# A change to a kernel

A Trainium2 kernel in raw Bass. Each change is traced through the code before it is run; then its result is given, and at the end why.

## The inputs

From the reference program:

~~~python
kernel_name = 'mk_seq_postln_d2_jaxref_r8_1966e7'
~~~

The reference program's inputs, by name, type and shape:

~~~text
L0_attn_x: float32 [16, 256, 128]
L0_attn_wq: float32 [128, 128]
L0_attn_wk: float32 [128, 128]
L0_attn_wv: float32 [128, 128]
L0_attn_wo: float32 [128, 128]
L0_ffn_Wfc_s: float32 [128, 512]
L0_ffn_bfc_s: float32 [512]
L0_ffn_Wproj_s: float32 [512, 128]
L0_ffn_bproj_s: float32 [128]
L0_ffn_Wr: float32 [128, 8]
L0_ffn_Wfc: float32 [8, 128, 512]
L0_ffn_bfc: float32 [8, 512]
L0_ffn_Wproj: float32 [8, 512, 128]
L0_ffn_bproj: float32 [8, 128]
L1_attn_Wq: float32 [128, 1024]
L1_attn_bq: float32 [1024]
L1_attn_Wk: float32 [128, 1024]
L1_attn_bk: float32 [1024]
L1_attn_Wv: float32 [128, 1024]
L1_attn_bv: float32 [1024]
L1_attn_Wo: float32 [1024, 128]
L1_attn_bo: float32 [128]
L1_ffn_ln_gamma: float32 [128]
L1_ffn_ln_beta: float32 [128]
L1_ffn_fc1_q: int32 [128, 512]
L1_ffn_fc1_scales: float32 [1, 512]
L1_ffn_fc1_bias: float32 [512]
L1_ffn_fc2_q: int32 [512, 128]
L1_ffn_fc2_scales: float32 [4, 128]
L1_ffn_fc2_bias: float32 [128]
~~~

## The kernel

This version passes the check below. Parts that the changes do not touch are left out, as marked.

~~~python
from contextlib import ExitStack
import numpy as np
import concourse.bass as bass
from concourse import mybir
F32 = mybir.dt.float32
BF16 = mybir.dt.bfloat16
F16 = mybir.dt.float16
U32 = mybir.dt.uint32
F32R = mybir.dt.float32r
I32 = mybir.dt.int32
ALU = mybir.AluOpType
ACT = mybir.ActivationFunctionType
AX = mybir.AxisListType
P = 128
D = 128
B, S = 16, 256
N = B * S
NT = N // P
TPB = S // P
H0, DK0 = 16, 8
NS = 3
SLOTS = 6
KST = SLOTS * DK0
ROW = H0 * S
VW = 32
NE, HID = 8, 512
EXP = NE + 1
HC = HID // P
# ... lines 29 to 34 left out
UNITS = 12
# ... lines 36 to 45 left out
PER = ROUTED // CHUNKS
ARENA2 = -(-(6 * NT * NE + 9 * NT + NT * NE // 2 + 2 * NE * (NT + 1) + 4 * NE + 2 * NT * NE + 4 * ROUTED
             + TCOLS * 7 + 2 * TCOLS + NE * NT) // 64) * 64
class Batch:
    def __init__(self, quad, rem, of=4, total=B):
        self.quad, self.rem, self.of, self.total = quad, rem, of, total
    def plus(self, k):
        r = self.rem + k
        return Batch(self.quad + r // self.of, r % self.of, self.of, self.total)
    def count(self, per, k=0):
        return self.quad * (self.of * per) + (self.rem * per + k)
    def fixed(self):
        return isinstance(self.quad, int)
    def index(self):
        return self.of * self.quad + self.rem if self.fixed() else None
    def valid(self):
        return not self.fixed() or 0 <= self.index() < self.total
def over_blocks(eng, step, tail=True):
    step(0)
    with eng.Fori(1, NBLK) as n:
        step(n)
    if tail:
        step(NBLK)
def has(n):
    return not isinstance(n, int) or 0 <= n < NBLK
def wait(eng, sem, value):
    if not isinstance(value, int) or value > 0:
        eng.wait_ge(sem, value)
def over_sequences(eng, first, step, end=B + 1):
    for b in range(first, 2):
        step(Batch(b // 4, b % 4))
    loops = (B - 4) // 4
    with eng.Fori(0, loops) as i:
        for r in range(4):
            step(Batch(i, 2 + r).plus(0))
# ... lines 81 to 86 stand in the diff
    loops = (B - AHEAD - 2) // 4
    with eng.Fori(0, loops) as i:
        for r in range(4):
            step(Batch(i, 2 + r).plus(0))
    for b in range(2 + 4 * loops, B):
        step(Batch(b // 4, b % 4))
# ... lines 93 to 98 stand in the diff
    loops = (NBLK - 4) // 2
    with eng.Fori(0, loops) as i:
        for k in range(2, 4):
            step(Batch(i, 0, 2, NBLK).plus(k))
    for n in range(2 + 2 * loops, NBLK + 1):
        step(block4(n))
def block4(n):
    return Batch(n // 2, n % 2, 2, NBLK)
def expert(k):
    return (k + 1) % EXP
def build(nc, t):
    ctx = ExitStack()
    with ctx:
        def sb(name, shape, dt=F32):
            return ctx.enter_context(nc.sbuf_tensor(name, shape, dt))
        def sem(name):
            return ctx.enter_context(nc.semaphore(name))
        bank = [ctx.enter_context(nc.psum_tensor(f"bank{i}", [P, 512], F32)) for i in range(8)]
        X = sb("X", [P, NT, D])
        XT = sb("XT", [P, N])
        b1 = sb("b1", [P, EXP, HC])
        def part(s):
            return parts[:, s:2 * NS - s:2 * NS - 1 - 2 * s, :]
        wqkvf = sb("wqkvf", [P, 3 * H1 * DH1])
        wq, wk, wv = (wqkvf[:, i * H1 * DH1:(i + 1) * H1 * DH1] for i in range(3))
        brow = wqkvf[:, 0:BIAS // 2].bitcast(BF16)
        wo = sb("wo", [P, 8, D])
        bq = sb("bq", [P, 8])
        bk = sb("bk", [P, 8])
        bv = sb("bv", [P, H1 * DH1])
        bo = sb("bo", [P, D])
        lead = sb("lead", [P, 6 * D + 2 * S])
        a0 = lead[:, 0:6 * D].rearrange("p (k d) -> p k d", d=D)
        rope = lead[:, 6 * D:].rearrange("p (k t) -> p k t", k=2)
        yg = lead[:, 0:4 * TPB * D].rearrange("p (r k d) -> p r k d", r=2, d=D)
# ... lines 134 to 153 left out
        def carve(arena):
            at = [0]
            def piece(words, dt=F32):
                at[0] += words
                ap = arena[:, at[0] - words:at[0]]
                return ap if dt is F32 else ap.bitcast(dt)
# ... lines 160 to 214 left out
        beat = sb("beat", [P, UNITS + 1])
        xn = sb("xn", [P, TBK, D])
        with ExitStack() as stage1:
# ... lines 218 to 220 left out
            ET = sb1("ET", [P, UNITS, 512])
            w1 = sb1("w1", [P, EXP, HID])
        with ExitStack() as stage2:
# ... lines 224 to 227 left out
            w1_coarse = sb2("w1_coarse", [P, EXP, HID], F32R)
            xsT = sb2("xsT", [P, 2, 2, P], F32R)
            spare = sb2("spare", [P, 8192 + UNITS * 512 - ARENA2 - 2 * BLK - EXP * HID - 4 * P])
            w1_fine = sb2("w1_fine", [P, EXP, HID], F32R)
            w2 = sb2("w2", [P, EXP, HC, D])
        w1p = (w1_coarse, w1_fine)
        arenaA3 = sb("arenaA3", [P, 8192])
        ET3 = sb("ET3", [P, UNITS, 512])
# ... lines 236 to 246 left out
        before = piece2(NE * (NT + 1)).rearrange("p (e n) -> p e n", e=NE)
        fill, tend, tbase, sbase = (piece2(NE) for _ in range(4))
        more = piece2(NE * NT).rearrange("p (e n) -> p e n", e=NE)
        place = piece2(NT * NE).rearrange("p (n e) -> p n e", e=NE)
        slotf = piece2(ROUTED)
        part_i = piece2(ROUTED, I32)
        tile_f, lane_f = piece2(ROUTED), piece2(ROUTED)
        past = piece2(TCOLS * 7).rearrange("p (t e) -> p t e", e=7)
        tabf = piece2(TCOLS)
        iota_t, iota_l = moec[:, 0:TCOLS], moec[:, TCOLS:TCOLS + P]
        full = moec[:, TCOLS + P:TCOLS + P + NT]
        ident = moec[:, TCOLS + P + NT:TCOLS + P + 2 * NT]
        keepm = moec[:, TCOLS + P + 2 * NT:]
        pieceH = carve(arenaB)
        hidS = pieceH(2 * HC * BLK).rearrange("p (r c t) -> p r c t", r=2, c=HC)
        hidt = pieceH(2 * HID).rearrange("p (r n) -> p r n", r=2)
        hidT = pieceH(2 * HID).rearrange("p (r n) -> p r n", r=2)
        pieceS = carve(spare)
        at_tile = pieceS(ROUTED * TCOLS // 2, F16).rearrange("p (k t) -> p k t", k=ROUTED)
        xs = pieceS(4 * D).rearrange("p (r d) -> p r d", r=4)
        ys = pieceS(3 * D).rearrange("p (r d) -> p r d", r=3)
        at_lane = arenaC[:, :].bitcast(F16).rearrange("p (k t) -> p k t", k=ROUTED)
        QK = arenaA3[:, :].rearrange("p (r k c t) -> p r k c t", r=2, k=2, c=8)
        stack = arenaA[:, :].bitcast(BF16).rearrange("p (r k h t) -> p r k h t", r=4, k=2, h=8)
        piece4 = carve(arenaA3)
        hT = piece4(2 * BLK).rearrange("p (r t) -> p r t", r=2)
        yT = piece4(2 * HC * BLK).rearrange("p (r c t) -> p r c t", r=2, c=HC)
        xn2 = piece4(BLK).rearrange("p (t d) -> p t d", d=D)
        base4 = piece4(2 * BLK).rearrange("p (r t d) -> p r t d", r=2, d=D)
        yo = piece4(BLK).rearrange("p (t d) -> p t d", d=D)
        half_bias = piece4(D)
        scr = nc.dram_tensor("scr", (2, 2 * NS, DK0, H0, S), BF16).ap()
        maxscr = nc.dram_tensor("maxscr", (2, NS, H0, S), BF16).ap()
        bscr = nc.dram_tensor("bscr", (NS, BIAS), BF16).ap()
        x1 = nc.dram_tensor("x1", (N, D), F32).ap()
        y1 = nc.dram_tensor("y1", (TILES * P, D), F32).ap()
        a0_in = sem("a0_in")
# ... lines 284 to 290 stand in the diff
        w4_in = sem("w4_in")
        consts = sem("consts")
        proj_done = sem("proj_done")
        vp_done = sem("vp_done")
        rope_read = sem("rope_read")
        rope_step = sem("rope_step")
        part1 = sem("part1")
        part_step = sem("part_step")
        scr_out = sem("scr_out")
        stack_in = [sem(f"stack_in{i}") for i in range(4)]
        max_out = sem("max_out")
        max_in = [sem(f"max_in{i}") for i in range(4)]
        v_copied = sem("v_copied")
        max_ready = sem("max_ready")
        max_taken = sem("max_taken")
        nm_step = sem("nm_step")
        nmt_ready = sem("nmt_ready")
        nmt_copied = sem("nmt_copied")
        sc_ready = sem("sc_ready")
        exp_done = sem("exp_done")
        sel_done = sem("sel_done")
        av_ready = sem("av_ready")
        rden_done = sem("rden_done")
        att_done = sem("att_done")
        av_copied = sem("av_copied")
        avT_ready = sem("avT_ready")
        attT_ready = sem("attT_ready")
        attT_copied = sem("attT_copied")
        wo_ready = sem("wo_ready")
        ln_step = sem("ln_step")
        rstd_step = sem("rstd_step")
        xn_done = sem("xn_done")
        xn_kept = sem("xn_kept")
        xT_ready = sem("xT_ready")
        xT_copied = sem("xT_copied")
# ... lines 326 to 401 left out
        def _(sp):
            def load_block(now):
                b = now.plus(AHEAD + 2)
                if now.fixed() and now.index() < 0:
                    wait(sp, vp_done, b.index() - 3)
                else:
                    sp.wait_ge(sc_ready, now.count(UNITS, UNITS))
# ... lines 409 to 411 left out
                src = t["xT"][:, at:at + S] if b.fixed() else t["xT"][:, bass.ds(at, S)]
                sp.dma_start(xb[:, b.rem, :], src).then_inc(xb_in[b.rem], 16)
            sp.dma_start(a0[:, :, :], t["a0"]).then_inc(a0_in, 16)
            load_block(Batch(-2, 2))
            sp.dma_start(rope[:, :, :], t["rope"]).then_inc(rope_in, 16)
            load_block(Batch(-2, 3))
            for dst, name in ((wr, "wr"), (rank, "rank")):
                sp.dma_start(dst[:, :], t[name]).then_inc(wr_in, 16)
            sp.dma_start(brem[:, 0, :], t["ball"]).then_inc(wr_in, 16)
            for dst, name in ((identb, "identb"), (maskb, "maskb"), (identf, "identf")):
                sp.dma_start(dst[:, :], t[name]).then_inc(w_in, 16)
            for lo in (0, 64):
                sp.dma_start(stack[lo + KST:lo + KST + NS, :, 1, :, :].rearrange("p r h t -> p r (h t)"),
                             t["ones"]).then_inc(w_in, 16)
            def step(b):
                nxt, n = b.plus(1), b.plus(AHEAD)
                if nxt.valid():
                    slot = nxt.rem % 2
                    sp.wait_ge(nmt_copied, nxt.count(1, 1))
                    sp.dma_start(maxscr[slot].rearrange("s h t -> (s h) t"),
                                 nmt[0:NS * H0, slot, :]).then_inc(max_out, 16)
                    sp.wait_ge(max_out, nxt.count(16, 16))
                    for q in range(2):
                        row = 64 * q + KST
                        sp.dma_start(stack[row:row + NS, nxt.rem, 0, :, :].rearrange("p (g h) t -> p g (h t)", g=2),
                                     maxscr[slot].rearrange("s (g q h) t -> q s g (h t)", g=2, q=2)[q]
                                     ).then_inc(max_in[nxt.rem], 16)
                if n.valid():
                    slot = n.rem % 2
                    sp.wait_ge(part_step, n.count(3, 3))
                    sp.dma_start(scr[slot].rearrange("i d h t -> (d h) i t"), parts[:, :, :]).then_inc(scr_out, 16)
                    load_block(b)
                    sp.wait_ge(scr_out, n.count(16, 16))
                    for q in range(2):
                        row = 64 * q
                        for m in (3, 2, 1):
                            src = bass.AP(scr.tensor, slot * 2 * NS * DK0 * ROW + q * ROW // 2,
                                          [[ROW, m * DK0], [(2 * NS - m) * DK0 * ROW, 2], [1, ROW // 2]])
# ... lines 450 to 457 stand in the diff
            sp.dma_start(wo[:, :, :], t["wo"].rearrange("(c p) n -> p c n", p=P)).then_inc(w3_in, 16)
            for dst, name in ((bv, "bv"), (bo, "bo"), (fb2, "fb2")):
                sp.dma_start(dst[:, :], t[name].partition_broadcast(P)).then_inc(w3_in, 16)
            sp.dma_start(sumb[:, :, :], t["sumb"]).then_inc(bias_in, 16)
            sp.dma_start(moec[:, :], t["moec"]).then_inc(bias_in, 16)
            sp.wait_ge(bpart_step, 5)
            sp.dma_start(bscr.rearrange("s (p n) -> p s n", p=P), bparts[:, :, :]).then_inc(bscr_out, 16)
            sp.wait_ge(bscr_out, 16)
            sp.dma_start(brow[0:NS, :], bscr).then_inc(brow_in, 16)
            sp.wait_ge(xn_kept, B)
            for q in range(4):
                at = q * (NT // 4)
                sp.dma_start(x1.rearrange("(n p) d -> p n d", p=P)[:, at:at + NT // 4, :],
                             X[:, at:at + NT // 4, :]).then_inc(x1_out[q], 16)
            sp.wait_ge(idx_ready, 1)
            sp.dma_start(fq[:, 0, :], t["fc1_q"]).then_inc(fq_in, 16)
            sp.dma_start(fq[:, 1, :].rearrange("p (c n) -> p c n", c=HC),
                         t["fc2_q"].rearrange("(c p) n -> p c n", p=P)).then_inc(fq_in, 16)
            sp.dma_start(fs[:, 0, :], t["fc1_scales"].partition_broadcast(P)).then_inc(fq_in, 16)
            sp.dma_start(fs[:, 1, :], t["fc2_scales"].partition_broadcast(P)).then_inc(fq_in, 16)
            for k in range(TILES):
                sp.wait_ge(y_done, k + 1)
                sp.dma_start(y1[k * P:(k + 1) * P, :], ys[:, k % 3, :]).then_inc(y_out[k % 3], 16)
            sp.wait_ge(t_down, TILES)
            for dst, name in ((wq, "wq"), (wk, "wk"), (wv, "wv")):
                sp.dma_start(dst, t[name]).then_inc(w3_in, 16)
            sp.dma_start(spread, t["spread"]).then_inc(spread_in, 16)
            def store(n):
                if has(n):
                    sp.wait_ge(xo_done, n + 1)
                    out = t["out"].rearrange("(n p) d -> p n d", p=P)
                    out = out[:, n * TBK:(n + 1) * TBK, :] if isinstance(n, int) else out[:, bass.ds(n * TBK, TBK), :]
                    sp.dma_start(out, xn[:, :, :]).then_inc(out_done, 16)
            over_blocks(sp, store)
            sp.wait_ge(out_done, NBLK * 16)
        @block.tensor
        def _(pe):
            def head_rows(h, rows):
                g, r = divmod(h, HG)
                lo = 64 * (g % 2)
                return slice(lo, lo + rows), (g // 2) * HG + r
            def project(b):
                x = xb[:, b.rem, :]
                if b.fixed():
                    wait(pe, v_copied, b.count(1, -1))
                    wait(pe, rope_read, b.count(2, 0))
                pe.wait_ge(xb_in[b.rem], b.quad * 16 + 16)
                wait(pe, nmt_copied, b.count(1, -2))
                nc.tensor.matmul(bank[6][:, 0:S], a0[:, 0, :], x, start=True, stop=True)
                nc.tensor.matmul(bank[6][:, S:2 * S], a0[:, 1, :], x, start=True, stop=True).then_inc(proj_done, 1)
                wait(pe, attT_copied, b.count(1, -5))
                nc.tensor.matmul(bank[7][:, 0:S], a0[:, 2, :], x, start=True, stop=True)
                nc.tensor.matmul(bank[7][:, S:2 * S], a0[:, 3, :], x, start=True, stop=True).then_inc(proj_done, 1)
            def project_values(b):
                x = xb[:, b.rem, :]
                pe.wait_ge(rope_read, b.plus(1).count(2, 1) if b.plus(1).valid() else 2 * B)
                if not b.plus(1).valid():
                    pe.wait_ge(nmt_copied, b.count(1, -1))
                for i in range(TPB):
                    last = nc.tensor.matmul(bank[6][:, i * D:(i + 1) * D], x[:, i * P:(i + 1) * P], a0[:, 4, :],
# ... lines 518 to 528 stand in the diff
                    heads = range(4 * g, 4 * g + 4) if u == 0 else range(4 * g + 2 * u - 2, 4 * g + 2 * u)
                    pair.append(heads)
                keys = P if u == 0 else S
                q0 = 0 if u == 0 else P
# ... lines 533 to 548 stand in the diff
                    g, u = paired(2 * p + side)
                    heads = range(4 * g, 4 * g + 4) if u == 2 else range(4 * g + 2 * u, 4 * g + 2 * u + 2)
                    pair.append(heads)
                k0 = P if u == 2 else 0
                n_q = S - k0
                for n in range(len(heads)):
                    for side in range(2):
                        rows, hp = head_rows(pair[side][n], KST + NS)
                        last = nc.tensor.matmul(bank[side][:, n * n_q:(n + 1) * n_q],
                                                stack[rows, b.rem, 1, hp, k0:k0 + P], stack[rows, b.rem, 0, hp, k0:S],
                                                start=(n == 0), stop=True, skip_group_check=True)
                        if n == len(heads) - 1:
                            last.then_inc(sc_ready, 1)
            def weigh_values(b, g):
                pe.wait_ge(sel_done, b.count(UNITS, 6 * (g // 2) + 5 + g % 2))
                if g == 0:
                    pe.wait_ge(v_copied, b.count(1, 1))
                if g % 2 == 0:
                    wait(pe, av_copied, b.count(2, g // 2 - 1))
                out = bank[4 + g // 2][:, (g % 2) * S:(g % 2 + 1) * S]
                v = V0[:, b.rem]
                for r in range(HG):
                    h = HG * g + r
                    q = slice(VW * r, VW * (r + 1))
                    nc.tensor.matmul(out[q, :], v[:, 0, h, :], ET[:, 3 * g + r // 2, (r % 2) * S:(r % 2 + 1) * S],
                                     start=(g % 2 == 0), stop=False, skip_group_check=True)
                for r in range(HG):
                    h = HG * g + r
                    q = slice(VW * r, VW * (r + 1))
                    last = nc.tensor.matmul(out[q, P:S], v[:, 1, h, :], ET[:, 3 * g + 2, r * P:(r + 1) * P],
                                            start=False, stop=True, skip_group_check=True)
                last.then_inc(av_ready, 1)
            def transpose_values(b, a):
                pe.wait_ge(av_copied, b.count(2, a + 1))
                if a == 0:
# ... lines 584 to 594 left out
            def transpose_max(b):
                pe.wait_ge(nm_step, b.count(4, 4))
                wait(pe, ln_step, b.count(5, -14))
                if b.fixed():
                    wait(pe, v_copied, min(b.index() + 2, B))
# ... lines 600 to 625 left out
            def route(first, end):
                if first == 0:
                    pe.wait_ge(wr_in, 48)
                    pe.wait_ge(max_taken, B * UNITS)
                pe.wait_ge(xT_copied, -(-end // TPB))
                for i in range(first, end):
# ... lines 632 to 634 left out
            def step(b):
                now, nxt, nxt2, prev, prev2 = b, b.plus(1), b.plus(2), b.plus(-1), b.plus(-2)
                values, n = b.plus(AHEAD - 1), b.plus(AHEAD)
                for p in range(UNITS // 2):
# ... lines 639 to 669 left out
                    if b.fixed() and b.index() == B - 1:
                        early = NT - 4 * TPB
                        route(early * p // 6, early * (p + 1) // 6)
# ... lines 673 to 686 left out
            pe.wait_ge(exp_done, B * UNITS)
# ... lines 688 to 701 left out
            def shared_down(n):
# ... lines 703 to 706 left out
                for i in range(TBK):
# ... lines 708 to 710 left out
                    for c in range(HC):
                        last = nc.tensor.matmul(out, hidS[:, n % 2, c, i * P:(i + 1) * P], w2[:, NE, c, :],
# ... lines 713 to 732 left out
            def expert_up(k):
# ... lines 734 to 737 left out
                nc.tensor.matmul(out, ones_b[:, :], brow[:, bass.ds(e * HID, HID)], start=True, stop=False)
                for n, (v, u) in enumerate(PRODUCTS):
                    last = nc.tensor.matmul(out, xsT[:, k % 2, u, :],
                                            w1p[v][:, bass.ds(e, 1), :].rearrange("p o n -> p (o n)"),
# ... lines 742 to 750 left out
            def expert_down(k):
# ... lines 752 to 755 left out
                nc.tensor.matmul(out, ones_b[:, :], brow[:, bass.ds(e * D + NE * HID, D)], start=True, stop=False,
                                 skip_group_check=True)
                for c in range(HC):
                    last = nc.tensor.matmul(out, hidT[:, k % 2, c * P:(c + 1) * P],
                                            w2[:, bass.ds(e, 1), c, :].rearrange("p o d -> p (o d)"),
# ... lines 761 to 772 left out
            pe.wait_ge(w1_fined, EXP)
# ... lines 774 to 786 left out
            def transpose_sum(b):
                pe.wait_ge(c_xn, b.count(1, 1))
                if not b.fixed() or b.index() >= 2:
# ... lines 790 to 794 left out
            def project3(b, j):
# ... lines 796 to 810 left out
                else:
                    if b.fixed() and b.index() == 0 and j == 8:
# ... lines 813 to 818 left out
            def scores3(b, i):
                half, _, u, pairs = unit3(2 * i)
                pe.wait_ge(relu_done, b.count(16, 2 * pairs[-1] + 2))
                wait(pe, s3_taken, b.count(UNITS, 2 * i))
# ... lines 823 to 831 left out
            def weigh3(b, g):
                pe.wait_ge(s3_taken, b.count(UNITS, 6 * (g // 2) + 6))
# ... lines 834 to 836 left out
                wait(pe, c_copied, min(b.index() + (3 if g >= 2 else 2), B) if b.fixed() else b.count(1, 3 if g >= 2 else 2))
# ... lines 838 to 854 left out
            def spread3(b, v):
# ... lines 856 to 859 left out
                for i in range(2):
                    for part in range(2):
                        last = nc.tensor.matmul(bank[6 + v % 2][:, i * S:(i + 1) * S],
                                                spread_r[:, 2 * v + i, :], recs[:, part, :],
                                                start=(part == 0), stop=(part == 1))
# ... lines 865 to 872 left out
            def cosformer(b, beside={}):
                nxt, prev = b.plus(1), b.plus(-1)
                for i in range(UNITS // 2):
# ... lines 876 to 934 left out
            pe.wait_ge(s3_taken, UNITS * B)
            pe.wait_ge(att3_done, HG * (B - 1))
            pe.wait_ge(deq_step, 4)
            cosformer(Batch(B // 4, 0), {3: lambda: transpose4(block4(0)), 5: lambda: up4(block4(0))})
            transpose4(block4(1))
            pe.wait_ge(num_copied, HG * B)
            over_pairs(pe, ffn)
        @block.vector
        def _(dve):
            nc.vector.memset(V0[:, :, :, :, DK0 + 1:VW], 0.0)
            nc.vector.memset(V0[:, :, :, :, DK0:DK0 + 1], 1.0)
            nc.vector.memset(nmp[:, :, :, :], 0.0)
            nc.vector.memset(ones3[:, :, :], 0.0).then_inc(ones_step, 1)
            dve.wait_ge(ones_step, 1)
            for g in range(HG):
                nc.vector.memset(ones3[:, g, g:g + 1], 1.0)
            nc.vector.memset(epsc[:, :], EPS)
            nc.vector.memset(mhalf[:, :], -0.5).then_inc(consts, 1)
            def pass_on():
                nc.vector.tensor_copy(beat[:, UNITS:UNITS + 1], mhalf[:, 0:1])
            def rotate(b):
                wait(dve, rope_step, b.count(1, 0))
                for k in range(2):
                    dve.wait_ge(proj_done, b.count(2, k + 1))
                    nc.vector.tensor_tensor(ropet[:, k], bank[6 + k][:, :].rearrange("p (a t) -> p a t", a=2),
                                            rope[:, :, :], op=ALU.mult).then_inc(rope_read, 1)
                dve.wait_ge(rope_read, b.count(2, 2))
                wait(dve, part_step, b.count(3, 0))
                nc.vector.tensor_tensor(qk[:, :, :], ropet[:, :, 0, :], ropet[:, :, 1, :], op=ALU.add).then_inc(rope_step, 1)
            def take_max(b, i):
                g, u = paired(i)
                dve.wait_ge(max_ready, b.count(UNITS, i + 1))
                if i == 0:
                    wait(dve, nm_step, b.count(4, 0))
                if u == 0:
# ... lines 970 to 976 stand in the diff
                wait(dve, nmt_ready, b.count(1, 0))
                nc.vector.tensor_copy(nmp[:, :, 0, :], nm[:, :, :]).then_inc(nm_step, 1)
                dve.wait_ge(nm_step, b.count(4, 1))
                nc.vector.tensor_tensor(nmr[:, :, :], nm[:, :, :], nmp[:, :, 0, :], op=ALU.subtract).then_inc(nm_step, 1)
                dve.wait_ge(nm_step, b.count(4, 2))
                nc.vector.tensor_copy(nmp[:, :, 1, :], nmr[:, :, :]).then_inc(nm_step, 1)
                dve.wait_ge(nm_step, b.count(4, 3))
                nc.vector.tensor_tensor(nmp[:, :, 2, :], nmr[:, :, :], nmp[:, :, 1, :], op=ALU.subtract).then_inc(nm_step, 1)
            def normalise(b, a):
                dve.wait_ge(avT_ready, b.count(2, a + 1))
                av = bank[7 - a][:, :].rearrange("p (n d) -> p n d", d=VW)
                nc.vector.reciprocal(rden[:, a], av[:, :, DK0:DK0 + 1]).then_inc(rden_done, 1)
                dve.wait_ge(rden_done, b.count(2, a + 1))
                if a == 0:
                    wait(dve, attT_ready, b.count(1, 0))
                half = att0[:, :, a * D // 2:(a + 1) * D // 2].rearrange("p t (h d) -> p t h d", d=DK0)
                nc.vector.tensor_tensor(half, av[:, :, 0:DK0].rearrange("p (t h) d -> p t h d", t=TPB),
# ... lines 994 to 1001 stand in the diff
                nc.vector.tensor_tensor(yres[:, 0:TPB, :], bank[6][:, 0:TPB * D].rearrange("p (t d) -> p t d", d=D),
                                        x, op=ALU.add).then_inc(ln_step, 1)
            def statistics(b):
                dve.wait_ge(ln_step, b.count(5, 1))
                for i in range(TPB):
                    nc.vector.bn_stats(bst[:, i, :], yres[:, i, :]).then_inc(ln_step, 1)
            def aggregate(b):
                dve.wait_ge(ln_step, b.count(5, 3))
                pass_on()
                for i in range(TPB):
                    nc.vector.bn_aggr(mv[:, i, :], bst[:, i, :]).then_inc(ln_step, 1)
            def apply_norm(b):
                dve.wait_ge(rstd_step, b.count(2, 2))
                wait(dve, xT_ready, b.count(1, 0))
                wait(dve, xn_kept, b.count(1, 0))
                for i in range(TPB):
                    last = nc.vector.tensor_scalar(xn[:, i, :], yres[:, i, :], mv[:, i, 0:1], rstd[:, i:i + 1],
                                                   ALU.subtract, ALU.mult)
                last.then_inc(xn_done, 1)
            def step(b):
                nxt2, prev, prev2, n = b.plus(2), b.plus(-1), b.plus(-2), b.plus(AHEAD)
                for p in range(UNITS // 2):
                    if nxt2.valid():
                        take_max(nxt2, 2 * p)
                        take_max(nxt2, 2 * p + 1)
                    if p == 1 and n.valid():
                        rotate(n)
                    if p == 2 and prev2.valid():
                        apply_norm(prev2)
                    if p in (3, 4) and prev.valid():
                        normalise(prev, p - 3)
                if nxt2.valid():
                    split_max(nxt2)
                if prev.valid():
                    residual(prev)
# ... lines 1037 to 1049 left out
            dve.wait_ge(sc_ready, UNITS * B)
            dve.wait_ge(max_ready, UNITS * B)
# ... lines 1052 to 1060 left out
            gated(nc.vector.tensor_reduce(gmax, logits, axis=AX.X, op=ALU.max))
            gated(nc.vector.tensor_tensor(probs, logits, every(gmax), op=ALU.subtract))
            dve.wait_ge(gate_exp, 1)
            gated(nc.vector.tensor_reduce(gsum, prb2, axis=AX.X, op=ALU.add))
            gated(nc.vector.reciprocal(grec, gsum))
            gated(nc.vector.tensor_tensor(probs, prb2, every(grec), op=ALU.mult))
            for p, top, wm, sel in ((probs, top1, wmax, sel1), (prb2, top2, wmax2, sel2)):
                gated(nc.vector.tensor_reduce(top, p, axis=AX.X, op=ALU.max))
                gated(nc.vector.tensor_tensor(ge, p, every(top), op=ALU.is_ge))
                gated(nc.vector.tensor_tensor(wt, ge, ranks, op=ALU.mult))
                gated(nc.vector.tensor_reduce(wm, wt, axis=AX.X, op=ALU.max))
                gated(nc.vector.tensor_tensor(sel, wt, every(wm), op=ALU.is_equal))
                if sel is sel1:
# ... lines 1074 to 1080 left out
            def shared_sum(n):
# ... lines 1082 to 1084 left out
                x = X[:, n * TBK:(n + 1) * TBK, :]
# ... lines 1086 to 1092 left out
            def give_slots():
# ... lines 1094 to 1104 left out
                slotted(nc.vector.tensor_reduce(fill, more, axis=AX.X, op=ALU.add))
# ... lines 1106 to 1110 left out
                for k, sel in enumerate((sel1, sel2)):
                    slotted(nc.vector.tensor_tensor(wt, place, sel, op=ALU.mult))
                    slotted(nc.vector.tensor_reduce(slotf[:, k * NT:(k + 1) * NT], wt, axis=AX.X, op=ALU.add))
# ... lines 1114 to 1118 left out
            def give_experts():
                slotted(nc.vector.tensor_tensor(past, iota_t.rearrange("p (t o) -> p t o", o=1).to_broadcast([P, TCOLS, 7]),
                                                tend[:, None, 0:7].to_broadcast([P, TCOLS, 7]), op=ALU.is_ge))
                slotted(nc.vector.tensor_reduce(tabf, past, axis=AX.X, op=ALU.add))
# ... lines 1123 to 1164 left out
            def add_experts(b):
                slot = b.rem % 2
                at = b.count(TPB)
                g = gsel[:, :, at:at + TPB] if b.fixed() else gsel[:, :, bass.ds(at, TPB)]
                wait(dve, c_step, b.count(9, 0))
                nc.vector.tensor_copy(gs[:, :, :], g).then_inc(c_step, 1)
                dve.wait_ge(yg_in[slot], (b.quad * 2 + b.rem // 2) * 64 + 64)
                dve.wait_ge(c_step, b.count(9, 1))
                for i in range(TPB):
                    x = X[:, at + i, :] if b.fixed() else X[:, bass.ds(at + i, 1), :].rearrange("p o d -> p (o d)")
# ... lines 1175 to 1206 left out
            def add_bias3(b, u):
                dve.wait_ge(p3_ready, b.count(UNITS, u + 9))
# ... lines 1209 to 1214 left out
            def weight3(b, j):
                dve.wait_ge(s3_ready, b.count(UNITS, j + 1))
# ... lines 1217 to 1247 left out
            def residual3(b):
                dve.wait_ge(o3_ready, b.count(1, 1))
                at = b.count(TPB)
                x = X[:, at:at + TPB, :] if b.fixed() else X[:, bass.ds(at, TPB), :]
# ... lines 1252 to 1264 left out
            def apply3(b):
                dve.wait_ge(rstd3_step, b.count(2, 2))
                at = b.count(TPB)
                for i in range(TPB):
                    x = X[:, at + i, :] if b.fixed() else X[:, bass.ds(at + i, 1), :].rearrange("p o d -> p (o d)")
# ... lines 1270 to 1272 left out
            def cosformer(b, beside={}):
                nxt, prev, prev2 = b.plus(1), b.plus(-1), b.plus(-2)
                for j in range(UNITS):
# ... lines 1276 to 1301 left out
            def tile4(n, i):
                at = n.count(TBK, i)
                return X[:, at, :] if n.fixed() else X[:, bass.ds(at, 1), :].rearrange("p o d -> p (o d)")
# ... lines 1305 to 1320 left out
                dve.wait_ge(down4_ready, n.count(1, 1))
                dve.wait_ge(base_step, n.count(2, 2))
                wait(dve, xo_done, n.count(1))
                nc.vector.scalar_tensor_tensor(yo[:, :, :], bank[4 + n.rem][:, :].rearrange("p (t d) -> p t d", d=D), 0.5,
                                               base4[:, n.rem], op0=ALU.mult, op1=ALU.add).then_inc(z_step, 1)
                dve.wait_ge(z_step, n.count(9, 10))
                for i in range(TBK):
                    nc.vector.bn_stats(bst[:, i, :], yo[:, i, :]).then_inc(z_step, 1)
                dve.wait_ge(z_step, n.count(9, 14))
                pass_on()
                for i in range(TBK):
                    nc.vector.bn_aggr(mv[:, i, :], bst[:, i, :]).then_inc(z_step, 1)
            def apply_last(n):
                dve.wait_ge(rstd4_step, n.count(2, 2))
                wait(dve, out_done, n.count(16))
                for i in range(TBK):
                    last = nc.vector.tensor_scalar(xn[:, i, :], yo[:, i, :], mv[:, i, 0:1], rstd[:, i:i + 1],
                                                   ALU.subtract, ALU.mult)
                last.then_inc(xo_done, 1)
            def ffn(n):
                nxt2, prev = n.plus(2), n.plus(-1)
                if nxt2.valid():
                    moments(nxt2)
                    apply_pre(nxt2)
                if prev.valid():
                    residual4(prev)
                    apply_last(prev)
            def prepare(n):
                moments(n)
                apply_pre(n)
            cosformer(Batch(B // 4, 0), {1: lambda: prepare(block4(0)), 5: lambda: prepare(block4(1))})
            ffn(block4(0))
            apply3(Batch(0, B - 1).plus(0))
            dve.wait_ge(xn3_done, B)
            nc.vector.tensor_copy(beat[:, UNITS:UNITS + 1], mhalf[:, 0:1]).then_inc(z_step, 9)
# ... lines 1356 to 1372 stand in the diff
                if u == 0:
                    wait(act, av_ready, b.count(4, g - 3))
                nc.scalar.activation(ET[:, 3 * g + u, :], bank[i % 2][:, :], ACT.Exp, scale=DK0 ** -0.5).then_inc(exp_done, 1)
            def copy_values(b):
                act.wait_ge(vp_done, b.count(1, 1))
                wait(act, av_ready, b.count(4, -12))
                nc.scalar.activation(V0[:, b.rem, :, :, 0:DK0],
                                     bank[6][:, 0:TPB * D].rearrange("p (t h d) -> p t h d", t=TPB, d=DK0),
                                     ACT.Copy).then_inc(v_copied, 1)
            def first_part(b):
                act.wait_ge(rope_step, b.count(1, 1))
                wait(act, scr_out, b.count(16, 0))
                nc.scalar.activation(part(0), qk[:, :, :], ACT.Copy).then_inc(part1, 1)
            def copy_av(b, a):
                act.wait_ge(av_ready, b.count(4, 2 * a + 2))
                wait(act, avT_ready, b.count(2, a - 1))
                nc.scalar.activation(av0[:, a], bank[4 + a][:, :], ACT.Copy).then_inc(av_copied, 1)
            def second_part(b):
                act.wait_ge(part_step, b.count(3, 1))
                nc.scalar.activation(part(1), rem1[:, :, :], ACT.Copy).then_inc(part_step, 1)
            def copy_att(b):
                act.wait_ge(attT_ready, b.count(1, 1))
                wait(act, wo_ready, b.count(1, 0))
                nc.scalar.activation(attT0[:, :], bank[7][:, 0:S], ACT.Copy).then_inc(attT_copied, 1)
            def copy_tokens(b):
                act.wait_ge(xT_ready, b.count(1, 1))
                at = b.count(S)
                x = XT[:, at:at + S] if b.fixed() else XT[:, bass.ds(at, S)]
                nc.scalar.activation(x, bank[7][:, 0:S], ACT.Copy).then_inc(xT_copied, 1)
            def copy_max(b):
                act.wait_ge(nmt_ready, b.count(1, 1))
                wait(act, max_out, b.count(16, -16))
                nc.scalar.activation(nmt[:, b.rem % 2, :], bank[6][:, 0:S // 2].bitcast(BF16), ACT.Copy).then_inc(nmt_copied, 1)
            def step(b):
                nxt, prev, prev2 = b.plus(1), b.plus(-1), b.plus(-2)
                values, n = b.plus(AHEAD - 1), b.plus(AHEAD)
                for i in range(UNITS):
# ... lines 1410 to 1430 left out
            def coarse(experts):
                for k in experts:
                    nc.scalar.activation(w1_coarse[:, k, :], w1[:, k, :], ACT.Copy).then_inc(w1_split, 1)
# ... lines 1434 to 1436 left out
            act.wait_ge(max_ready, UNITS * B)
            act.wait_ge(w1_in, (1 + 2 * EXP) * 16)
# ... lines 1439 to 1444 left out
            for n in range(NBLK):
                for c in range(HC):
# ... lines 1447 to 1449 left out
                    nc.scalar.activation(hidS[:, n % 2, c, :], bank[c][:, :], ACT.Gelu_apprx_tanh,
                                         bias=b1[:, 0, c:c + 1]).then_inc(sgelu_done, 1)
# ... lines 1452 to 1465 left out
            def copy_sum(b):
                act.wait_ge(c_xT, b.count(1, 1))
                at = b.count(S)
                x = XT[:, at:at + S] if b.fixed() else XT[:, bass.ds(at, S)]
                nc.scalar.activation(x, bank[4][:, 0:S], ACT.Copy).then_inc(c_copied, 1)
            def cosformer(b, beside={}):
# ... lines 1472 to 1476 left out
                for j in range(UNITS):
                    if j in beside:
                        beside[j]()
                    if j < 8 and nxt.valid():
                        act.wait_ge(p3_ready, nxt.count(UNITS, j + 1))
                        if j == 0:
                            wait(act, s3_ready, nxt.count(UNITS, -UNITS))
# ... lines 1484 to 1514 left out
            act.wait_ge(s3_ready, UNITS * B)
# ... lines 1516 to 1519 left out
        def _(pool):
            zero = pool.to_reg(0.0)
            def remainder(b):
                pool.wait_ge(part1, b.count(1, 1))
                nc.gpsimd.tensor_tensor(rem1[:, :, :], qk[:, :, :], part(0), op=ALU.subtract).then_inc(part_step, 1)
            def third_part(b):
                pool.wait_ge(part_step, b.count(3, 2))
                nc.gpsimd.tensor_tensor(part(2), rem1[:, :, :], part(1), op=ALU.subtract).then_inc(part_step, 1)
            def select(b, i):
                g, u = paired(i)
                pool.wait_ge(exp_done, b.count(UNITS, i + 1))
# ... lines 1531 to 1542 left out
            def keep(b):
                pool.wait_ge(xn_done, b.count(1, 1))
                at = b.count(TPB)
                x = X[:, at:at + TPB, :] if b.fixed() else X[:, bass.ds(at, TPB), :]
# ... lines 1547 to 1557 left out
            def step(b):
                prev2, n = b.plus(-2), b.plus(AHEAD)
                if b.fixed() and b.index() == B - 5:
                    split_bias()
                for i in range(UNITS):
# ... lines 1563 to 1582 left out
            def fine(experts):
                for k in experts:
                    pool.wait_ge(w1_split, 1 if k == NE else k + 2)
                    nc.gpsimd.tensor_tensor(w1_fine[:, k, :], w1[:, k, :], w1_coarse[:, k, :].bitcast(F32),
# ... lines 1587 to 1589 left out
            pool.wait_ge(sc_ready, UNITS * B)
            pool.wait_ge(max_ready, UNITS * B)
# ... lines 1592 to 1613 left out
            for k in range(TILES):
                wait(pool, t_xtr, k - 3)
                nc.gpsimd.indirect_dma_start(xs[:, k % 4, :], None, x1[:, :],
                                             bass.IndirectOffsetOnAxis(ap=idx[:, k:k + 1], axis=0)
# ... lines 1618 to 1627 left out
            def fetch_experts(b):
                slot = b.rem % 2
                at = b.count(TPB)
                mine = slotu[:, :, at:at + TPB] if b.fixed() else slotu[:, :, bass.ds(at, TPB)]
                wait(pool, c_step, b.count(9, -12) if not b.fixed() or b.index() >= 2 else 0)
# ... lines 1633 to 1635 left out
                for k in range(2):
                    for i in range(TPB):
                        nc.gpsimd.indirect_dma_start(yg[:, slot, k * TPB + i, :], None, y1[:, :],
                                                     bass.IndirectOffsetOnAxis(ap=idxs[:, slot, k, i:i + 1], axis=0)
# ... lines 1640 to 1645 left out
            def keep_sum(b):
                pool.wait_ge(c_xn, b.count(1, 1))
                at = b.count(TPB)
                x = X[:, at:at + TPB, :] if b.fixed() else X[:, bass.ds(at, TPB), :]
                nc.gpsimd.tensor_copy(x, xn[:, 0:TPB, :]).then_inc(c_kept, 1)
            def cosformer(b):
                nxt2, prev = b.plus(2), b.plus(-1)
                if nxt2.valid():
                    fetch_experts(nxt2)
                    finish_sum(nxt2)
                    wait(pool, p3_ready, nxt2.count(UNITS, -UNITS))
# ... lines 1657 to 1659 left out
                    x = XT[:, at:at + S] if nxt2.fixed() else XT[:, bass.ds(at, S)]
# ... lines 1661 to 1671 left out
            pool.wait_ge(s3_ready, UNITS * B)
            nc.gpsimd.tensor_tensor(half_bias[:, :], fb2[:, :], mhalf[:, 0:1].to_broadcast([P, D]), op=ALU.mult).then_inc(bias_step, 1)
            def twice(n):
                at = n.count(TBK)
                x = X[:, at:at + TBK, :] if n.fixed() else X[:, bass.ds(at, TBK), :]
# ... lines 1677 to 1681 left out
            def ffn(n):
# ... lines 1683 to 1685 left out
                if n.valid():
                    if n.fixed() and n.index() == 0:
# ... lines 1688 to 1707 left out
    at = np.arange(P)
# ... lines 1709 to 1724 left out
def layout(i):
# ... lines 1726 to 1730 left out
    b1 = np.concatenate([i["L0_ffn_bfc_s"][None], i["L0_ffn_bfc"]]).reshape(EXP, HC, P).transpose(2, 0, 1)
    ball = np.concatenate([i["L0_ffn_bfc"].reshape(-1), i["L0_ffn_bproj"].reshape(-1), i["L0_ffn_bproj_s"]])
    return {
        "x": x, "xT": x.T, "a0": np.stack([w.T for w in a0], 1),
        "wr": i["L0_ffn_Wr"], "w1s": i["L0_ffn_Wfc_s"], "w1": i["L0_ffn_Wfc"], "w2s": i["L0_ffn_Wproj_s"],
        "w2": i["L0_ffn_Wproj"], "b1": b1, "ball": ball.reshape(P, BCOL),
# ... lines 1737 to 1755 left out
~~~

## The check

Each version is built for the chip and then run in the instruction-level simulator with its race detector on. The run must end, and the outputs must be finite and agree with the reference within bounds. A version can fail by a data race, a semaphore race, a deadlock, NaN or inf, wrong values, a read of memory that it has not written, or a refusal by the build. The simulator fills memory that was never written with NaN and refuses most reads of bytes that still belong to an earlier tile. The race detector takes semaphore waits and drains, with what follows from them, as order. Queue order serves between TensorE's matmuls and transposes, except in the row-tile case below; on another engine it does not order a compute instruction's write after an earlier compute instruction's read, whatever the distance. It also counts as data races, when nothing orders them, two engines on one PSUM bank and 32-partition quadrant, reads included; two matmuls from different row tiles of one tiling mode into one bank and quadrant; and two Pool instructions in which different Q7 cores both read or both write the same 16 partitions, the cores being counted from each operand's start partition. A wait on an engine's compute instruction covers its earlier compute instructions. Most reads of SBUF or PSUM bytes last written under another tensor's name are refused, padding included.

## Change 1, to the kernel above

~~~diff
--- before.py
+++ after.py
@@ -81,6 +81,7 @@
     for b in range(2 + 4 * loops, end):
         step(Batch(b // 4, b % 4))
 AHEAD = 4
+LATER = {0: 8, 10: 4, 11: 5, 12: 6, 13: 7}
 def over_heads(eng, step):
     for b in range(-AHEAD, 2):
         step(Batch(b // 4, b % 4))
@@ -93,6 +94,10 @@
 def paired(i):
     p, side = divmod(i, 2)
     return 2 * (p // 3) + side, p % 3
+def early(b):
+    return b.fixed() and b.index() < 2
+def max_bank(b, p):
+    return 0 if early(b) and p % 2 == 1 else 2
 def over_pairs(eng, step):
     for n in range(1, 2):
         step(block4(n))
@@ -284,7 +289,7 @@
         rope_in = sem("rope_in")
         w_in = sem("w_in")
         wr_in = sem("wr_in")
-        x_in = sem("x_in")
+        x_in = [sem(f"x_in{i}") for i in range(4)]
         xb_in = [sem(f"xb_in{i}") for i in range(4)]
         w1_in = sem("w1_in")
         w3_in = sem("w3_in")
@@ -450,8 +455,6 @@
                             sp.dma_start(stack[row:row + m * DK0, n.rem, :, :, :].rearrange("p k h t -> p k (h t)"),
                                          src).then_inc(stack_in[n.rem], 16)
                             row += m * DK0
-                if b.fixed() and b.index() == -2:
-                    sp.dma_start(X[:, :, :], t["x"].rearrange("(n p) d -> p n d", p=P)).then_inc(x_in, 16)
             over_heads(sp, step)
             for dst, name in ((bq, "bq"), (bk, "bk"), (dtab, "dtab"), (fb1, "fb1"), (gam, "gam"), (bet, "bet")):
                 sp.dma_start(dst[:, :], t[name]).then_inc(w3_in, 16)
@@ -518,11 +521,12 @@
                                             start=True, stop=True)
                 last.then_inc(vp_done, 1)
             def max_pair(b, p):
+                first = max_bank(b, p)
                 if b.fixed() and b.index() == 0 and p == 0:
                     pe.wait_ge(w_in, 80)
                 if p == 0:
                     pe.wait_ge(stack_in[b.rem], (b.quad + 1) * 96)
-                wait(pe, max_taken, b.count(UNITS, 2 * p))
+                wait(pe, max_taken, b.count(UNITS, 2 * p - (2 if early(b) else 0)))
                 pair = []
                 for side in range(2):
                     g, u = paired(2 * p + side)
@@ -533,16 +537,18 @@
                 for n in range(len(heads)):
                     for side in range(2):
                         rows, hp = head_rows(pair[side][n], KST)
-                        nc.tensor.matmul(bank[2 + side][:, n * keys:(n + 1) * keys],
+                        nc.tensor.matmul(bank[first + side][:, n * keys:(n + 1) * keys],
                                          stack[rows, b.rem, 0, hp, q0:q0 + P], stack[rows, b.rem, 1, hp, 0:keys],
                                          start=(n == 0), stop=False, skip_group_check=True)
                 for side in range(2):
-                    diag = bank[2 + side][:, :].rearrange("p (h k) -> p h k", k=keys)[:, :, keys - P:keys]
+                    diag = bank[first + side][:, :].rearrange("p (h k) -> p h k", k=keys)[:, :, keys - P:keys]
                     nc.tensor.matmul(diag, identb[:, :], maskb[:, None, :].to_broadcast([P, len(heads), P]),
                                      start=False, stop=True, skip_group_check=True).then_inc(max_ready, 1)
             def score_pair(b, p):
                 if p == 0:
                     pe.wait_ge(max_in[b.rem], (b.quad + 1) * 32)
+                    if b.fixed() and b.index() == 0:
+                        pe.wait_ge(max_taken, 2 * UNITS)
                 wait(pe, exp_done, b.count(UNITS, 2 * p))
                 pair = []
                 for side in range(2):
@@ -970,7 +976,7 @@
                     out, keys = nm[:, 0, 4 * g:4 * g + 4], P
                 else:
                     out, keys = nm[:, 1, 4 * g + 2 * u - 2:4 * g + 2 * u], S
-                nc.vector.tensor_reduce(out, bank[2 + i % 2][:, :].rearrange("p (h k) -> p h k", k=keys),
+                nc.vector.tensor_reduce(out, bank[max_bank(b, i // 2) + i % 2][:, :].rearrange("p (h k) -> p h k", k=keys),
                                         axis=AX.X, op=ALU.max, negate=True).then_inc(max_taken, 1)
             def split_max(b):
                 dve.wait_ge(max_taken, b.count(UNITS, UNITS))
@@ -994,8 +1000,7 @@
                                         rden[:, a].rearrange("p (t h) d -> p t h d", t=TPB)
                                         .to_broadcast([P, TPB, H0 // 2, DK0]), op=ALU.mult).then_inc(att_done, 1)
             def residual(b):
-                if b.fixed() and b.index() == 0:
-                    dve.wait_ge(x_in, 16)
+                dve.wait_ge(x_in[b.rem], b.quad * 16 + 16)
                 dve.wait_ge(wo_ready, b.count(1, 1))
                 at = b.count(TPB)
                 x = X[:, at:at + TPB, :] if b.fixed() else X[:, bass.ds(at, TPB), :]
@@ -1356,17 +1361,35 @@
             over_pairs(dve, ffn)
         @block.scalar
         def _(act):
+            def load_rows(b):
+                at = b.count(TPB)
+                src = t["x"].rearrange("(n p) d -> p n d", p=P)
+                if b.fixed():
+                    act.dma_start(X[:, at:at + TPB, :], src[:, at:at + TPB, :]).then_inc(x_in[b.rem], 16)
+                else:
+                    act.dma_start(X[:, bass.ds(at, TPB), :], src[:, bass.ds(at, TPB), :]).then_inc(x_in[b.rem], 16)
+            def load_expert(e):
+                if isinstance(e, int):
+                    n = expert(e) - 1
+                    first, second = (t["w1s"], t["w2s"]) if n < 0 else (t["w1"][n], t["w2"][n])
+                    act.dma_start(w1[:, e, :], first).then_inc(w1_in, 16)
+                    act.dma_start(w2[:, e], second.rearrange("(c p) n -> p c n", p=P)).then_inc(w1_in, 16)
+                else:
+                    act.dma_start(w1[:, bass.ds(e, 1), :], t["w1"].rearrange("e p n -> p e n")[:, bass.ds(e, 1), :]
+                                  ).then_inc(w1_in, 16)
+                    act.dma_start(w2[:, bass.ds(e, 1)].rearrange("p o c n -> p (o c) n"),
+                                  t["w2"].rearrange("e (c p) n -> p e c n", p=P)[:, bass.ds(e, 1)]
+                                  .rearrange("p o c n -> p (o c) n")).then_inc(w1_in, 16)
             def load_later(b):
-                part = {-1: 0, 0: 1, 1: 2, 14: 3, 15: 4}.get(b.index() if b.fixed() else None)
-                if part is None:
-                    return
-                if part == 0:
-                    act.dma_start(b1[:, :, :], t["b1"]).then_inc(w1_in, 16)
-                for e in range(2 * part, min(2 * part + 2, EXP)):
-                    n = expert(e) - 1
-                    act.dma_start(w1[:, e, :], t["w1s"] if n < 0 else t["w1"][n]).then_inc(w1_in, 16)
-                    act.dma_start(w2[:, e], (t["w2s"] if n < 0 else t["w2"][n])
-                                  .rearrange("(c p) n -> p c n", p=P)).then_inc(w1_in, 16)
+                if b.fixed():
+                    if b.index() == -1:
+                        act.dma_start(b1[:, :, :], t["b1"]).then_inc(w1_in, 16)
+                    if b.index() in LATER:
+                        load_expert(LATER[b.index()])
+                elif b.rem % 2 == 0:
+                    load_expert(b.quad * 2 - (1 if b.rem == 0 else 0))
+                if b.valid():
+                    load_rows(b)
             def exponentials(b, i):
                 g, u = paired(i)
                 act.wait_ge(sc_ready, b.count(UNITS, i + 1))
~~~

### Trace

**Step 1, the hunks in order.**
- `LATER` maps 0 to 8 and 10..13 to 4..7.
- `early` and `max_bank` pick PSUM bank base 0 or 2.
- `x_in` becomes four semaphores.
- SP loses the one load of X at index -2.
- `max_pair` writes `bank[first + side]`, and its `max_taken` wait is two lower for early sequences.
- `score_pair` gains a wait for `max_taken` 24 at sequence 0.
- `take_max` reads `bank[max_bank(b, i // 2) + i % 2]`.
- `residual` waits on `x_in[b.rem]` for every b.
- ACT gains `load_rows` and `load_expert`. `load_later` is rescheduled over X, w1, w2, `x_in` and `w1_in`.

**Step 2, which experts are loaded.** `over_heads` runs fixed -4..1. Its loop count is (16-4-2)//4 = 2, giving b = 2..9 in registers, then fixed 10..15. In the loop `Batch(i, 2 + r).plus(0)` gives (quad, rem) = (i,2), (i,3), (i+1,0), (i+1,1).
- `b.quad * 2 - (1 if b.rem == 0 else 0)` at b=2 is 0, at b=4 is 2·1-1 = 1, at b=6 is 2, at b=8 is 2·2-1 = 3.
- The fixed ones give 8 at b=0 and 4,5,6,7 at b=10..13.

All nine slots are loaded once. `expert(e) - 1` is e for e<8 and -1 for 8, so the register form, which takes `t["w1"]` at e, agrees with the integer form, and the shared weights land in slot 8 = NE. The increments are b1 plus 18, or 19·16, and `act.wait_ge(w1_in, (1 + 2 * EXP) * 16)` asks exactly 304. It is the total, so several DMAs in flight on the one semaphore cannot satisfy it early.

**Step 3, shapes of the register DMAs.** w1: destination [128,1,512], source `e p n -> p e n` cut to [128,1,512]. w2: destination [128,1,4,128] merged to [128,4,128], with o step 512 = 4·128. Source: e step 512·128 = 65536, c step 128·128 = 16384, and 4·16384 = 65536, so `(o c)` merges. The partition stays in dim 0 and the last dim is contiguous. The DMAs are plain copies without a cast, issued from ACT, which the Trainium skill's DMA page allows as HWDGE. Descriptors are far below 65,535 per engine.

**Step 4, are w1 and w2 free at these later times?** w1 is a stage 1 tensor. `spare` is sized so that `w1_fine` starts after 8192 + UNITS·512 words, which is w1's place, and w2 lies beyond. The printed writers of `w1_coarse` and `w1_fine` are `coarse` and `fine`. ACT passes the 304 wait before the part where the split would be made, and `fine` waits `w1_split`. Loading later only narrows the interval. The call site of `coarse` is left out.

**Step 5, rows of X.** `if b.valid(): load_rows(b)` gives 0..15. `b.count(TPB)` is quad·8 + rem·2, so b=6 (quad 1, rem 2) is 12 and b=15 is 30..31: all 32 tiles. `residual(prev)` at DVE step b waits `x_in[rem]` for quad·16+16. For sequence 0 that is 16 on `x_in[0]`, for sequence 6 it is 32 on `x_in[2]`, for 15 it is 64 on `x_in[3]`. Each matches the (quad+1)-th load. `plus(-1)` from rem 0 gives quad-1, rem 3, as it must.

**Step 6, can load b+4 fill the count that residual(b) waits on?** Both use one semaphore. Load b+4 is issued in ACT step b+4. Within its earlier steps ACT handles `prev2`, whose `copy_tokens` waits `xT_ready`. That needs `xn_done`, which follows `rstd_step` and hence the `ln_step` of that sequence's residual. By step b+3 `prev2` is b+1, and residual(b+1) comes after the DVE's wait for x_in of b. So load b's full count was seen before load b+4 is issued. The exact calls in ACT's step are left out, but `prev2` is defined there. No mixing shows.

**Step 7, X against its other users.** Pool's `keep(b)` writes the rows of b after `xn_done`, itself after residual(b), itself after the load. SP reads X for x1 after `xn_kept` reaches B. Rows of different sequences are disjoint. Does the DVE wait close a cycle? For `x_in`, residual(b-1) needs only ACT's step b-1, which does not need that residual.

**Step 8, early max pairs.** `max_pair(0)` runs at step -2 and `max_pair(1)` at -1. Pairs 0,2,4 use banks 2,3, and 1,3,5 use banks 0,1.
- Sequence 0: p=0 waits -2 and p=1 waits 0, both skipped on untouched banks. p=2 waits 2 (pair 0 taken, banks 2,3). p=3 waits 4 (pair 1, banks 0,1). p=5 waits 8 (pair 3).
- Sequence 1: p=0 waits 10, so sequence 0's pair 4 is taken. p=1 waits 12, pair 5.
- Sequence 2: not early, p=0 waits 24, banks 2,3 only.

Every reuse is behind the reader's `max_taken`. The DVE computes the same base from the same index, and both sides reach 0 and 1 as fixed batches (step(-2), step(-1)).

**Step 9, handover of banks 0 and 1 to scores.** `score_pair` at sequence 0, p=0 waits `max_taken` 24, so all twelve reads of both sequences are over before `bank[side]` is written. Could that wait deadlock? It would if scores of 0 were issued in step -1, before `max_pair(1, 5)`. SP's step fetches `max_in` for `nxt`, and `load_block(now)` waits `sc_ready` of `now` only when the index is not negative, so scores are for `now`: step 0. By then both early sequences have been issued, and `take_max` needs only `max_ready` and older `nm_step`. No cycle appears. Later pairs wait `exp_done` as before.

**Step 10, row tiles and written bits.** Side 0 uses rows from 0, side 1 from 64, into different banks. `start=(n == 0)` clears each bank's bits first, and the identity matmul accumulates into the same `first + side`. No bank receives both row tiles. Other users of banks 0,1 in steps -4..-1 are not printed; the printed head stages use 4..7.

**Step 11, other waits and resources.** The SP load at -2 had only residual's `x_in` as a printed waiter. Three more semaphores are added; the Trainium skill gives 256 per core, and the total here cannot be formed from the printed lines.

**Step 12, weighing.** No fault is found. The riskiest new access is the first score write into banks 0 and 1 after the DVE's max reads, closed by `pe.wait_ge(max_taken, 2 * UNITS)`. Second is the reuse of `x_in[b.rem]`, closed by the chain through `xT_ready`. What stays open is the omitted call sites. The forecast is that this version passes.

Verdict before the run: it passes the check (chance of passing: 83 in 100).

### Result

The version passed the check. It also gave the right result on a Trainium2 chip.

## Why change 1 passed

A near version read memory that it had not written, or went out of bounds:

~~~text
RuntimeError: Attempt to read data for sbuf tensor w1 (id: 62) accessed memory that's uninitialized
~~~

From that version to this one:

~~~diff
--- before.py
+++ after.py
@@ -1388,5 +1388,5 @@
                         load_expert(LATER[b.index()])
                 elif b.rem % 2 == 0:
-                    load_expert(b.quad * 2 + (b.rem // 2 - 1) % 2)
+                    load_expert(b.quad * 2 - (1 if b.rem == 0 else 0))
                 if b.valid():
                     load_rows(b)
~~~

The easiest place to break was the slot arithmetic for experts loaded inside the register loop, where `w1` is filled one slot per call. `over_heads` passes (quad, rem) = (0,2), (1,0), (1,2), (2,0) for the even b = 2, 4, 6, 8. `load_expert(b.quad * 2 - (1 if b.rem == 0 else 0))` gives 0, 1, 2, 3 there, and `LATER` gives 8, 4, 5, 6, 7, so all nine slots are written.

The near expression `b.quad * 2 + (b.rem // 2 - 1) % 2` gives 0, 3, 2, 5 on the same trips, since (-1) % 2 is 1. Slot 1 is never loaded and slot 5 is loaded twice. The number of DMAs is unchanged, so `act.wait_ge(w1_in, (1 + 2 * EXP) * 16)` still reaches 304 and opens. The message then names sbuf tensor `w1` as uninitialized; the likely reader is `coarse`, which copies `w1[:, k, :]`.

The deciding rule comes from the code and the message: a wait on the total completion count shows that all the loads landed, not which slots they filled. The banks borrowed for early maxima are guarded separately by `pe.wait_ge(max_taken, 2 * UNITS)`, and `x_in[b.rem]` by `b.quad * 16 + 16`.

The trace in hindsight. The forecast was right. Step 2 decided it by running the four register trips to slots 0, 1, 2, 3 and adding the five fixed ones; the near version fails at exactly that sum. The recounts hold: 19 increments of 16 are 304, row tiles reach 30..31, and the early `max_taken` waits listed in step 8 are 2, 4, 8, 10, 12. One sentence of step 4 is false in part: "Loading later only narrows the interval" does not hold for slots 6, 7 and 8. The old `load_later` filled 6 and 7 at b = 14 and 8 at b = 15, and the new one fills them at 12, 13 and 0, so they load earlier. The pass shows no harm from it. Steps 4, 6, 9 and 10 leaned on left-out lines: the call of `coarse`, ACT's step body, the place of the score calls, and other users of banks 0 and 1. The pass settles those doubts for the simulator's check. On the chip only the right result is known.

To carry over. When loads move into a register-indexed loop split by (quad, rem), list the slot of every trip together with the fixed ones and check that each slot is written once, because a wait on the total count passes even when one slot is skipped and another loaded twice.
